# Two transformer layers: linear attention with routed experts, banded attention with DFT mixing

A Trainium2 kernel in raw Bass, and a series of changes to it. Each change is traced through the code, then its result is given.

Each of the 8 batches passes through layer 0 (causal linear attention, 160 routed experts and one shared expert) and layer 1 (banded attention and a DFT-based mixing matrix). `run_batches` runs one iteration per batch; its 81 steps feed expert pairs through PE, scalar and vector, while `banded(i - 1, s)` finishes the previous batch and `linear(i + 1, s)` prepares the next one. At step `s` the tanh goes to `tb`, vector forms the activation in `ub`, `gated` multiplies the previous step's activation by its gates into `hb`, and `down` accumulates into `yp`. The three banks of `side` serve all the attention work in turn, and SP loads `xin` and stores `osb`. Beyond each queue's own order, ordering between and within engines comes from semaphores with running counts, plus `drain` on vector and gpsimd.

## The inputs

The reference program's inputs, by name, type and shape:

~~~text
L0_attn_hidden_states: float32 [8, 512, 128]
L0_attn_w_q: float32 [32, 128]
L0_attn_w_k: float32 [32, 128]
L0_attn_w_v: float32 [32, 128]
L0_attn_w_o: float32 [128, 32]
L0_attn_gate: float32 [1]
L0_attn_memory: float32 [32, 32]
L0_attn_memory_norm: float32 [32]
L0_ffn_router_w: float32 [160, 128]
L0_ffn_expert_bias: float32 [160]
L0_ffn_w_gate: float32 [160, 64, 128]
L0_ffn_w_down: float32 [160, 128, 64]
L0_ffn_w_gate_shared: float32 [64, 128]
L0_ffn_w_down_shared: float32 [128, 64]
L1_attn_Wq: float32 [128, 128]
L1_attn_bq: float32 [128]
L1_attn_Wk: float32 [128, 128]
L1_attn_bk: float32 [128]
L1_attn_Wv: float32 [128, 128]
L1_attn_bv: float32 [128]
L1_attn_Wo: float32 [128, 128]
L1_attn_bo: float32 [128]
L1_ffn_w_freq_real: float32 [128, 128]
L1_ffn_w_freq_imag: float32 [128, 128]
L1_ffn_bias: float32 [128]
~~~

## The kernel

This version passes the check below.

~~~python
from contextlib import ExitStack
import numpy as np
import concourse.bass as bass
from concourse import mybir
F32 = mybir.dt.float32
BF16 = mybir.dt.bfloat16
ALU = mybir.AluOpType
ACT = mybir.ActivationFunctionType
AX = mybir.AxisListType
NB, SEQ, H = 8, 512, 128
P = 128
NT = SEQ // P
DM = 32
NE, INTER = 160, 64
NP = NE // 2
NJ = NP + 1
GE = 32
NG = NE // GE
PPG = GE // 2
NH, HD = 16, 8
HALF = 64
WIN = P + 2 * HALF
NU = NT * NH // 2
LN_EPS, EPS, GATE_EPS = 1e-5, 1e-6, 1e-9
ROUTED_SCALE = 2.5
SAT = 16.64
BIG = 1e30
PACK_A = [("ident", P), ("wq0", DM), ("wk0", DM), ("wv0", DM), ("causal", P), ("router", NE), ("ebias", 2 * NE),
          ("gate", 1), ("mhalf", NT), ("eps", NT), ("wo0", P), ("mem", DM), ("norm", 1), ("normrow", DM)]
PACK_B = [("wq", P), ("wk", P), ("wv", P), ("wo", P), ("band", WIN), ("bv", P), ("bo", P), ("fbias", P), ("bq", 1),
          ("bk", 1), ("headmask", 4), ("cos", P), ("sin", P), ("nsin", P), ("fr", P), ("fi", P), ("wgs", INTER),
          ("wds", P)]
def columns(pack):
    at, out = 0, {}
    for name, width in pack:
        out[name] = (at, at + width)
        at += width
    return out, at
COL_A, WIDTH_A = columns(PACK_A)
COL_B, WIDTH_B = columns(PACK_B)
Y_BACK, LN3_B, T3, QKV, V4, UNITS = 0, 2, 3, 4, 6, 7
POST = UNITS + NU + 3
PROJ, LN4_B, T4, FFN = POST + 1, POST + 3, POST + 4, POST + 5
LN1_A, LN1_B, T1, QKV0 = POST, POST + 2, POST + 3, POST + 6
CAUSAL, NUM, TCOMB, OPROJ = QKV0 + 4, QKV0 + 6, QKV0 + 8, QKV0 + 9
LN2_B, T2, ROUTER = OPROJ + 2, OPROJ + 3, OPROJ + 4
TOPK, GATES, CT = ROUTER + 1, ROUTER + 3, 79
def run_batches(eng, prologue, iteration, epilogue):
    prologue()
    iteration(0, False, True)
    with eng.Fori(1, NB - 1) as i:
        iteration(i, True, True)
    iteration(NB - 1, True, False)
    epilogue()
def window(t):
    lo, hi = max(0, P * t - HALF), min(SEQ, P * t + P + HALF)
    return lo, hi, lo - (P * t - HALF)
def chunk(t, c):
    if t == 0 and c == 0:
        return HALF, HALF
    return c * P, HALF if (t == NT - 1 and c == 1) else P
def chunk_tokens(m):
    return max(0, P * m - HALF), min(SEQ, P * m + HALF)
def build(nc, x, pack_a, pack_b, pack_c, w_up, w_down, out):
    with ExitStack() as ctx:
        def sb(name, shape, dt=F32):
            return ctx.enter_context(nc.sbuf_tensor(name, shape, dt))
        def sem(name):
            return ctx.enter_context(nc.semaphore(name))
        zp = ctx.enter_context(nc.psum_tensor("zp", [P, 2, SEQ], F32))
        gp = ctx.enter_context(nc.psum_tensor("gp", [P, 2, SEQ], F32))
        yp = ctx.enter_context(nc.psum_tensor("yp", [P, SEQ], F32))
        side = ctx.enter_context(nc.psum_tensor("side", [P, 3, SEQ], F32))
        pa = sb("pa", [P, WIDTH_A])
        pb = sb("pb", [P, WIDTH_B])
        pc = sb("pc", [P, PPG * P + P], BF16)
        a = {n: pa[:, lo:hi] for n, (lo, hi) in COL_A.items()}
        c = {n: pb[:, lo:hi] for n, (lo, hi) in COL_B.items()}
        spread = pc[:, 0:PPG * P]
        identb = pc[:, PPG * P:]
        wup = sb("wup", [P, NE * INTER])
        wdn = sb("wdn", [P, NP, P])
        sg_gate = sb("sg_gate", [P, 4])
        flag = sb("flag", [P, 2])
        memn = sb("memn", [DM, DM + 1])
        wds = sb("wds", [INTER, P])
        rT = sb("rT", [P, 2, P])
        ffn = sb("ffn", [P, P])
        x2Tn, x2Tc = sb("x2Tn", [P, SEQ]), sb("x2Tc", [P, SEQ])
        cTn, cTc = sb("cTn", [P, NG, SEQ], BF16), sb("cTc", [P, NG, SEQ], BF16)
        tb = sb("tb", [P, 2, SEQ])
        ub = sb("ub", [P, 3, SEQ])
        hb = sb("hb", [P, 3, SEQ])
        ysb = sb("ysb", [P, SEQ])
        stats = [sb(f"stats{n}", [P, NT, 6]) for n in range(4)]
        mv = [sb(f"mv{n}", [P, NT, 2]) for n in range(4)]
        ve = [sb(f"ve{n}", [P, NT]) for n in range(4)]
        rstd = [sb(f"rstd{n}", [P, NT]) for n in range(4)]
        xh01, xh23 = sb("xh01", [P, NT, P]), sb("xh23", [P, NT, P])
        xh = [xh01, xh01, xh23, xh23]
        xin = sb("xin", [P, NT, P])
        x1n, x1c = sb("x1n", [P, NT, P]), sb("x1c", [P, NT, P])
        xT = sb("xT", [P, SEQ])
        x1T = x3T = xT
        low, sg = sb("low", [DM, 2, SEQ]), sb("sg", [DM, 2, SEQ])
        elu = low
        va0 = sb("va0", [P, NT, DM + 1])
        at_cols = [0, SEQ, SEQ + 3 * P, SEQ + 5 * P, SEQ + 6 * P]
        qm = sb("qm", [P, 4, SEQ])
        AT = qm[:, :, :].rearrange("p a b -> p (a b)")
        dn, rc = sb("dn", [P, 8]), sb("rc", [P, 8])
        cmA, cmB, comb = sb("cmA", [P, NT, DM]), sb("cmB", [P, NT, DM]), sb("comb", [P, NT, DM])
        cbT = sb("cbT", [DM, SEQ])
        lg, key, rep, ex = (sb(n, [P, NT, NE]) for n in ("lg", "key", "rep", "ex"))
        sel = rep
        ex1 = prob = wt = cw = ex
        r1 = lg
        top = sb("top", [P, NT, 8])
        tot = sb("tot", [P, 4, NT])
        parts = sb("parts", [P, NT, NG, 3, GE], BF16)
        x2, x2b, x3, x3b = (sb(n, [P, NT, P]) for n in ("x2", "x2b", "x3", "x3b"))
        kT = sb("kT", [P, SEQ])
        va = sb("va", [P, NT + 1, NH, HD + 1])
        sm = sb("sm", [P, 2, 2, WIN])
        pr = sm
        mn = sb("mn", [P, 2, 2])
        pT = sb("pT", [P, 2, 4, P])
        rd = sb("rd", [P, NH])
        cx = sb("cx", [P, NT, P])
        cxT = sb("cxT", [P, SEQ])
        x4T = cxT
        osb = sb("osb", [P, NT, P])
        s_a, s_b, s_c, s_x, s_out = sem("s_a"), sem("s_b"), sem("s_c"), sem("s_x"), sem("s_out")
        s_w = [sem(f"s_w{g}") for g in range(NG)]
        s_gate, s_memn, s_rT, s_wds = sem("s_gate"), sem("s_memn"), sem("s_rT"), sem("s_wds")
        s_f1, s_f2, s_ffnw, s_ones = sem("s_f1"), sem("s_f2"), sem("s_ffnw"), sem("s_ones")
        s_z, s_t, s_u, s_g, s_h, s_y = (sem(n) for n in ("s_z", "s_t", "s_u", "s_g", "s_h", "s_y"))
        s_ysb, s_x2Tc, s_cTc, s_x1c = sem("s_ysb"), sem("s_x2Tc"), sem("s_cTc"), sem("s_x1c")
        s_var = [sem(f"s_var{n}") for n in range(4)]
        s_rstd = [sem(f"s_rstd{n}") for n in range(4)]
        s_xh = [sem(f"s_xh{n}") for n in range(4)]
        (f_T1, f_qk0, f_v0, f_num, f_Tcomb, f_oproj, f_T2, f_router, f_cT) = (
            sem(n) for n in ("f_T1", "f_qk0", "f_v0", "f_num", "f_Tcomb", "f_oproj", "f_T2", "f_router", "f_cT"))
        (f_Ty, f_T3, f_q, f_k, f_v, f_v4, f_Tctx, f_proj, f_T4, f_ffn) = (
            sem(n) for n in ("f_Ty", "f_T3", "f_q", "f_k", "f_v", "f_v4", "f_Tctx", "f_proj", "f_T4", "f_ffn"))
        (s_x1T, s_low, s_elu, s_sg, s_v0, s_comb, s_cbT, s_x1, s_x2T, s_lg, s_ex, s_prob, s_wt, s_sc,
         s_parts) = (sem(n) for n in (
             "s_x1T", "s_low", "s_elu", "s_sg", "s_v0", "s_comb", "s_cbT", "s_x1", "s_x2T", "s_lg", "s_ex",
             "s_prob", "s_wt", "s_sc", "s_parts"))
        (s_x2, s_x2b, s_x3T, s_qm, s_kT, s_v, s_v4, s_cxT, s_x3, s_x3b, s_x4T, s_o) = (sem(n) for n in (
            "s_x2", "s_x2b", "s_x3T", "s_qm", "s_kT", "s_v", "s_v4", "s_cxT", "s_x3", "s_x3b", "s_x4T", "s_o"))
        f_AT, s_ATd, s_ATc, s_cT = sem("f_AT"), sem("s_ATd"), sem("s_ATc"), sem("s_cT")
        f_sc, s_sm, s_pr, f_pT, s_pT = sem("f_sc"), sem("s_sm"), sem("s_pr"), sem("f_pT"), sem("s_pT")
        f_pv, s_cx = sem("f_pv"), sem("s_cx")
        xv = x.rearrange("b (t p) h -> b p t h", p=P)
        ov = out.rearrange("b (t p) h -> b p t h", p=P)
        block = ctx.enter_context(nc.Block())
        @block.sync
        def _(sp):
            def load_x(b):
                sp.wait_ge(s_x1, b)
                sp.dma_start(xin[:, :, :], xv[b]).then_inc(s_x, 16)
            load_x(0)
            sp.dma_start(pa[:, :], pack_a).then_inc(s_a, 16)
            sp.dma_start(pc[:, :], pack_c).then_inc(s_c, 16)
            for g in range(NG):
                sp.dma_start(wup[:, g * GE * INTER:(g + 1) * GE * INTER],
                             w_up[:, g * GE * INTER:(g + 1) * GE * INTER]).then_inc(s_w[g], 16)
                sp.dma_start(wdn[:, g * PPG:(g + 1) * PPG, :], w_down[:, g * PPG:(g + 1) * PPG, :]).then_inc(s_w[g], 16)
                if g == 0:
                    sp.dma_start(pb[:, :], pack_b).then_inc(s_b, 16)
            def iteration(i, before, after):
                if after:
                    load_x(i + 1)
                if before:
                    sp.wait_ge(s_o, i)
                    sp.dma_start(ov[i - 1], osb[:, :, :]).then_inc(s_out, 16)
            def epilogue():
                sp.wait_ge(s_o, NB)
                sp.dma_start(ov[NB - 1], osb[:, :, :]).then_inc(s_out, 16)
                sp.wait_ge(s_out, 16 * NB)
            run_batches(sp, lambda: None, iteration, epilogue)
        @block.tensor
        def _(pe):
            def transposes(bank, src):
                for t in range(NT):
                    last = pe.transpose(side[:, bank, t * P:(t + 1) * P], src(t), a["ident"])
                return last
            def setup():
                pe.wait_ge(s_b, 16)
                for k, (p1, p2, s2) in enumerate((("fr", "fi", "sin"), ("fi", "fr", "nsin"))):
                    pe.matmul(side[:, 1 + k, 0:P], c[p1], c["cos"], start=True, stop=False)
                    last = pe.matmul(side[:, 1 + k, 0:P], c[p2], c[s2], start=False, stop=True)
                last.then_inc(s_f1, 1)
                pe.wait_ge(s_rT, 1)
                pe.matmul(side[:, 1, 0:P], rT[:, 0, :], c["cos"], start=True, stop=False)
                pe.matmul(side[:, 1, 0:P], rT[:, 1, :], c["nsin"], start=False, stop=True).then_inc(s_f2, 1)
                pe.wait_ge(s_ffnw, 1)
            def l0_T1(b, before):
                pe.wait_ge(s_xh[0], b + 1)
                pe.wait_ge(s_cT, 3 * b)
                if before:
                    pe.wait_ge(s_cx, NT * (b - 1))
                transposes(2, lambda t: xh[0][:, t, :]).then_inc(f_T1, 1)
            def l0_qkv(b, before):
                pe.wait_ge(s_x1T, b + 1)
                if before:
                    pe.wait_ge(s_x4T, b - 1)
                    pe.wait_ge(s_o, b - 1)
                pe.matmul(side[0:DM, 0, :], a["wq0"], x1T[:, :], start=True, stop=True)
                pe.matmul(side[0:DM, 1, :], a["wk0"], x1T[:, :], start=True, stop=True).then_inc(f_qk0, 1)
                for t in range(NT):
                    last = pe.matmul(side[:, 2, t * DM:(t + 1) * DM], x1T[:, t * P:(t + 1) * P], a["wv0"],
                                     start=True, stop=True)
                last.then_inc(f_v0, 1)
            def l0_causal(b):
                pe.wait_ge(s_sg, b + 1)
                pe.wait_ge(s_v0, b + 1)
                for bank, kts in enumerate(((0,), (1,), (2, 3))):
                    for kt in kts:
                        at = at_cols[kt] - at_cols[kts[0]]
                        n = SEQ - kt * P
                        last = pe.matmul(side[:, bank, at:at + n], sg[:, 1, kt * P:(kt + 1) * P], sg[:, 0, kt * P:],
                                         start=True, stop=True)
                    last.then_inc(f_AT, 1)
            def l0_num(b):
                pe.wait_ge(s_ATc, 3 * b + 3)
                pe.wait_ge(s_ATd, 4 * b + 4)
                w = DM + 1
                for qt in range(NT):
                    for kt in range(qt + 1):
                        at = at_cols[kt] + (qt - kt) * P
                        pe.matmul(side[:, 0, qt * w:(qt + 1) * w], AT[:, at:at + P], va0[:, kt, :],
                                  start=(kt == 0), stop=(kt == qt))
                for qt in range(NT):
                    last = pe.matmul(side[:, 0, (NT + qt) * w:(NT + qt + 1) * w], sg[:, 0, qt * P:(qt + 1) * P],
                                     memn[:, :], start=True, stop=True)
                last.then_inc(f_num, 1)
            def l0_Tcomb(b):
                pe.wait_ge(s_comb, b + 1)
                for t in range(NT):
                    last = pe.transpose(side[0:DM, 1, t * P:(t + 1) * P], comb[:, t, :], a["ident"])
                last.then_inc(f_Tcomb, 1)
            def l0_oproj(b):
                pe.wait_ge(s_cbT, b + 1)
                for t in range(NT):
                    last = pe.matmul(side[:, 2, t * P:(t + 1) * P], cbT[:, t * P:(t + 1) * P], a["wo0"][0:DM],
                                     start=True, stop=True)
                last.then_inc(f_oproj, 1)
            def l0_T2(b):
                pe.wait_ge(s_xh[1], b + 1)
                transposes(0, lambda t: xh[1][:, t, :]).then_inc(f_T2, 1)
            def l0_router(b):
                pe.wait_ge(s_x2T, b + 1)
                for t in range(NT):
                    last = pe.matmul(side[:, 1 + t // 2, (t % 2) * NE:(t % 2 + 1) * NE], x2Tn[:, t * P:(t + 1) * P],
                                     a["router"], start=True, stop=True)
                last.then_inc(f_router, 1)
            def l0_cT(b):
                pe.wait_ge(s_parts, b + 1)
                pe.wait_ge(s_lg, b + 1)
                for g in range(NG):
                    bank = side[:, g // 2, :].bitcast(BF16)
                    for t in range(NT):
                        at = (g % 2) * SEQ + t * P
                        last = pe.transpose(bank[0:3 * GE, at:at + P],
                                            parts[:, t, g, :, :].rearrange("p k e -> p (k e)"), identb)
                    if g % 2 or g == NG - 1:
                        last.then_inc(f_cT, 1)
            def l1_Ty(b, gates):
                pe.wait_ge(s_ysb, b + 1)
                pe.wait_ge(s_cT, 3 * gates)
                pe.wait_ge(s_o, b)
                transposes(0, lambda t: ysb[:, t * P:(t + 1) * P]).then_inc(f_Ty, 1)
            def l1_T3(b):
                pe.wait_ge(s_xh[2], b + 1)
                transposes(1, lambda t: xh[2][:, t, :]).then_inc(f_T3, 1)
            def l1_qkv(b):
                pe.wait_ge(s_x3T, b + 1)
                pe.matmul(side[:, 0, :], c["wq"], x3T[:, :], start=True, stop=True).then_inc(f_q, 1)
                pe.matmul(side[:, 2, :], c["wk"], x3T[:, :], start=True, stop=True).then_inc(f_k, 1)
                for m in range(NT):
                    lo, hi = chunk_tokens(m)
                    last = pe.matmul(side[0:hi - lo, 1, m * P:(m + 1) * P], x3T[:, lo:hi], c["wv"],
                                     start=True, stop=True)
                last.then_inc(f_v, 1)
            def l1_v4(b):
                pe.wait_ge(s_kT, b + 1)
                lo, hi = chunk_tokens(NT)
                pe.matmul(side[0:hi - lo, 2, 0:P], x3T[:, lo:hi], c["wv"], start=True, stop=True).then_inc(f_v4, 1)
            def scores(b, w):
                t, hp = w // (NH // 2), w % (NH // 2)
                lo, hi, off = window(t)
                if w == 0:
                    pe.wait_ge(s_qm, b + 1)
                else:
                    pe.wait_ge(s_sm, NU * b + w)
                for k in range(2):
                    r, j = (2 * hp + k) // 4, (2 * hp + k) % 4
                    last = pe.matmul(side[:, 0, k * WIN + off:k * WIN + off + hi - lo],
                                     qm[32 * r:32 * r + 32, j, t * P:(t + 1) * P], kT[32 * r:32 * r + 32, lo:hi],
                                     start=True, stop=True)
                last.then_inc(f_sc, 1)
            def turn_probs(b, w):
                t = w // (NH // 2)
                pe.wait_ge(s_pr, NU * b + w + 1)
                if w == 0:
                    pe.wait_ge(s_v, b + 1)
                else:
                    pe.wait_ge(s_pT, NU * b + w)
                for k in range(2):
                    for cc in ((1, 0) if t == 0 else (0, 1)):
                        col, rows = chunk(t, cc)
                        last = pe.transpose(side[0:rows, 1, (2 * k + cc) * P:(2 * k + cc + 1) * P],
                                            pr[:, w % 2, k, col:col + rows], a["ident"])
                last.then_inc(f_pT, 1)
            def context(b, w):
                t, hp = w // (NH // 2), w % (NH // 2)
                pe.wait_ge(s_pT, NU * b + w + 1)
                if w == 0:
                    pe.wait_ge(s_v4, b + 1)
                elif hp == 0:
                    pe.wait_ge(s_cx, NT * b + t)
                for k in range(2):
                    h = 2 * hp + k
                    for cc in range(2):
                        _, rows = chunk(t, cc)
                        last = pe.matmul(side[:, 2, h * (HD + 1):(h + 1) * (HD + 1)], pT[0:rows, w % 2, 2 * k + cc, :],
                                         va[0:rows, t + cc, h, :], start=(cc == 0), stop=(cc == 1))
                if hp == NH // 2 - 1:
                    last.then_inc(f_pv, 1)
            def l1_Tctx(b):
                pe.wait_ge(s_cx, NT * b + NT)
                pe.wait_ge(s_sm, NU * b + NU)
                transposes(0, lambda t: cx[:, t, :]).then_inc(f_Tctx, 1)
            def project(f_sem, srcT, w):
                for t in range(NT):
                    last = pe.matmul(side[:, 1, t * P:(t + 1) * P], srcT[:, t * P:(t + 1) * P], w, start=True, stop=True)
                last.then_inc(f_sem, 1)
            def l1_proj(b):
                pe.wait_ge(s_cxT, b + 1)
                pe.wait_ge(s_pT, NU * b + NU)
                project(f_proj, cxT, c["wo"])
            def l1_T4(b):
                pe.wait_ge(s_xh[3], b + 1)
                transposes(0, lambda t: xh[3][:, t, :]).then_inc(f_T4, 1)
            def l1_ffn(b):
                pe.wait_ge(s_x4T, b + 1)
                pe.wait_ge(s_x3, b + 1)
                project(f_ffn, x4T, ffn[:, :])
            def up(i, j):
                if j == 0:
                    pe.wait_ge(s_x2Tc, i + 1)
                pe.wait_ge(s_u, NJ * i + max(0, j - 1))
                if j < NP:
                    pe.matmul(zp[:, j % 2, :], wup[:, j * P:(j + 1) * P], x2Tc[:, :], start=True, stop=True).then_inc(s_z, 1)
                else:
                    pe.matmul(zp[0:INTER, j % 2, :], c["wgs"], x2Tc[:, :], start=True, stop=True).then_inc(s_z, 1)
            def gates(i, j):
                if j == 0:
                    pe.wait_ge(s_cTc, i + 1)
                pe.wait_ge(s_h, NP * i + max(0, j - 1))
                g, u = j // PPG, j % PPG
                pe.matmul(gp[:, j % 2, :], spread[0:3 * GE, u * P:(u + 1) * P], cTc[0:3 * GE, g, :],
                          start=True, stop=True).then_inc(s_g, 1)
            def down(i, j):
                if j == 0:
                    pe.wait_ge(s_ysb, i)
                if j < NP:
                    pe.wait_ge(s_h, NP * i + j + 1)
                    pe.matmul(yp[:, :], wdn[:, j, :], hb[:, j % 3, :], start=(j == 0), stop=False).then_inc(s_y, 1)
                else:
                    pe.wait_ge(s_u, NJ * i + j + 1)
                    pe.matmul(yp[:, :], wds[:, :], ub[0:INTER, j % 3, :], start=False, stop=True).then_inc(s_y, 1)
            def banded(b, s, g):
                w = s - UNITS
                if s == Y_BACK:
                    l1_Ty(b, g)
                if s == T3:
                    l1_T3(b)
                if s == QKV:
                    l1_qkv(b)
                if s == V4:
                    l1_v4(b)
                if 0 <= w < NU:
                    scores(b, w)
                if 0 <= w - 1 < NU:
                    turn_probs(b, w - 1)
                if 0 <= w - 2 < NU:
                    context(b, w - 2)
                if s == POST:
                    l1_Tctx(b)
                if s == PROJ:
                    l1_proj(b)
                if s == T4:
                    l1_T4(b)
                if s == FFN:
                    l1_ffn(b)
            def linear(b, s, before):
                if s == T1:
                    l0_T1(b, before)
                if s == QKV0:
                    l0_qkv(b, before)
                if s == CAUSAL:
                    l0_causal(b)
                if s == NUM:
                    l0_num(b)
                if s == TCOMB:
                    l0_Tcomb(b)
                if s == OPROJ:
                    l0_oproj(b)
                if s == T2:
                    l0_T2(b)
                if s == ROUTER:
                    l0_router(b)
                if s == CT:
                    l0_cT(b)
            def iteration(i, before, after):
                for s in range(NJ + 2):
                    if s < NJ:
                        if s % PPG == 0 and isinstance(i, int) and i == 0 and s < NP:
                            pe.wait_ge(s_w[s // PPG], 32)
                        up(i, s)
                    if s < NP:
                        gates(i, s)
                    if before:
                        banded(i - 1, s, i + 1)
                    if after:
                        linear(i + 1, s, before)
                    if s >= 2:
                        down(i, s - 2)
            def prologue():
                pe.wait_ge(s_a, 16)
                pe.wait_ge(s_c, 16)
                setup()
                pe.wait_ge(s_memn, 1)
                pe.wait_ge(s_ones, 2)
                for s in range(NJ):
                    linear(0, s, False)
                pe.wait_ge(s_wds, 1)
            def epilogue():
                for s in range(NJ):
                    banded(NB - 1, s, NB)
            run_batches(pe, prologue, iteration, epilogue)
        @block.scalar
        def _(act):
            def setup():
                act.wait_ge(s_a, 16)
                act.activation(sg_gate[:, 0:1], a["gate"], ACT.Exp, scale=-1.0).then_inc(s_gate, 1)
                act.wait_ge(s_f1, 1)
                act.activation(rT[:, :, :], side[:, 1:3, 0:P], ACT.Copy).then_inc(s_rT, 1)
                act.wait_ge(s_f2, 1)
                act.activation(ffn[:, :], side[:, 1, 0:P], ACT.Copy, scale=1.0 / H).then_inc(s_ffnw, 1)
            def out_of_psum(dst, bank, full, value, done):
                act.wait_ge(full, value)
                act.activation(dst, side[:, bank, :], ACT.Copy).then_inc(done, 1)
            def linear(b, s):
                if s == T1:
                    out_of_psum(x1T[:, :], 2, f_T1, b + 1, s_x1T)
                if s == QKV0:
                    act.wait_ge(f_v0, b + 1)
                    act.activation(va0[:, :, 0:DM], side[:, 2, 0:NT * DM].rearrange("p (t e) -> p t e", t=NT),
                                   ACT.Copy).then_inc(s_v0, 1)
                if s == QKV0 + 1:
                    act.wait_ge(s_low, b + 1)
                    act.activation(elu[:, :, :], low[:, :, :], ACT.Exp).then_inc(s_elu, 1)
                if s == CAUSAL:
                    for bank, kt in enumerate((0, 1, 2)):
                        act.wait_ge(s_ATd, 4 * b + (1, 2, 4)[bank])
                        act.activation(AT[:, at_cols[kt] + P:at_cols[kt + 1]],
                                       side[:, bank, P:SEQ - kt * P], ACT.Copy).then_inc(s_ATc, 1)
                if s == TCOMB:
                    act.wait_ge(f_Tcomb, b + 1)
                    act.activation(cbT[:, :], side[0:DM, 1, :], ACT.Copy).then_inc(s_cbT, 1)
                if s == T2:
                    out_of_psum(x2Tn[:, :], 0, f_T2, b + 1, s_x2T)
                if s == TOPK:
                    act.wait_ge(s_lg, b + 1)
                    act.activation(ex[:, :, :], lg[:, :, :], ACT.Exp, scale=-1.0).then_inc(s_ex, 1)
                if s == CT:
                    act.wait_ge(s_cTc, b)
                    for k in range(3):
                        act.wait_ge(f_cT, 3 * b + k + 1)
                        n = 2 if k < 2 else 1
                        act.activation(cTn[0:3 * GE, 2 * k:2 * k + n, :].rearrange("p g t -> p (g t)"),
                                       side[0:3 * GE, k, :].bitcast(BF16)[:, 0:n * SEQ], ACT.Copy).then_inc(s_cT, 1)
            def banded(b, s):
                w = s - UNITS
                if s == T3:
                    out_of_psum(x3T[:, :], 1, f_T3, b + 1, s_x3T)
                if s == QKV:
                    act.wait_ge(f_k, b + 1)
                    act.activation(kT[:, :], side[:, 2, :], ACT.Identity, bias=c["bk"]).then_inc(s_kT, 1)
                if 0 <= w < NU:
                    exps(b, w)
                if 0 <= w - 1 < NU:
                    probs(b, w - 1)
                if s == POST:
                    out_of_psum(cxT[:, :], 0, f_Tctx, b + 1, s_cxT)
                if s == T4:
                    out_of_psum(x4T[:, :], 0, f_T4, b + 1, s_x4T)
            def exps(b, w):
                lo, hi, off = window(w // (NH // 2))
                act.wait_ge(s_sm, NU * b + w + 1)
                for k in range(2):
                    last = act.activation(pr[:, w % 2, k, off:off + hi - lo], sm[:, w % 2, k, off:off + hi - lo],
                                          ACT.Exp, scale=-1.0, bias=mn[:, w % 2, k:k + 1])
                last.then_inc(s_pr, 1)
            def probs(b, w):
                t = w // (NH // 2)
                act.wait_ge(f_pT, NU * b + w + 1)
                src = side[:, 1, :].rearrange("p (k q) -> p k q", k=4)
                if 0 < t < NT - 1:
                    act.activation(pT[:, w % 2, :, :], src, ACT.Copy).then_inc(s_pT, 1)
                    return
                for cc in range(2):
                    _, rows = chunk(t, cc)
                    last = act.activation(pT[0:rows, w % 2, cc::2, :], src[0:rows, cc::2, :], ACT.Copy)
                last.then_inc(s_pT, 1)
            def iteration(i, before, after):
                for s in range(NJ):
                    if s == 0:
                        if before:
                            act.wait_ge(s_z, NJ * i)
                        act.wait_ge(s_x2T, i + 1)
                        act.activation(x2Tc[:, :], x2Tn[:, :], ACT.Copy).then_inc(s_x2Tc, 1)
                        if before:
                            act.wait_ge(s_y, NJ * i)
                            act.activation(ysb[:, :], yp[:, :], ACT.Copy).then_inc(s_ysb, 1)
                    n = P if s < NP else INTER
                    act.wait_ge(s_z, NJ * i + s + 1)
                    act.wait_ge(s_u, NJ * i + max(0, s - 1))
                    act.activation(tb[0:n, s % 2, :], zp[0:n, s % 2, :], ACT.Tanh, scale=0.5).then_inc(s_t, 1)
                    if s == Y_BACK + 1:
                        act.wait_ge(s_x2, i)
                        act.wait_ge(s_x1, i + 1)
                        act.activation(x1c[:, :, :], x1n[:, :, :], ACT.Copy).then_inc(s_x1c, 1)
                    if before:
                        banded(i - 1, s)
                    if after:
                        linear(i + 1, s)
            def prologue():
                setup()
                for s in range(NJ):
                    linear(0, s)
            def epilogue():
                act.wait_ge(s_y, NJ * NB)
                act.activation(ysb[:, :], yp[:, :], ACT.Copy).then_inc(s_ysb, 1)
                for s in range(NJ):
                    banded(NB - 1, s)
            run_batches(act, prologue, iteration, epilogue)
        @block.vector
        def _(dve):
            def link(ins, wait=True):
                if wait:
                    dve.drain()
            def setup():
                dve.memset(va0[:, :, DM:DM + 1], 1.0).then_inc(s_ones, 1)
                dve.memset(va[:, :, :, HD:HD + 1], 1.0).then_inc(s_ones, 1)
                dve.wait_ge(s_a, 16)
                dve.wait_ge(s_gate, 1)
                link(dve.tensor_scalar(sg_gate[:, 1:2], sg_gate[:, 0:1], 1.0, None, ALU.add))
                link(dve.reciprocal(sg_gate[:, 2:3], sg_gate[:, 1:2]))
                link(dve.tensor_scalar(sg_gate[:, 3:4], sg_gate[:, 2:3], -1.0, 1.0, ALU.mult, ALU.add))
                link(dve.tensor_reduce(flag[:, 0:1], a["normrow"], AX.X, ALU.add))
                link(dve.tensor_scalar(flag[:, 1:2], flag[:, 0:1], EPS, None, ALU.is_ge))
                link(dve.tensor_scalar(memn[:, 0:DM], a["mem"][0:DM], sg_gate[0:DM, 2:3], flag[0:DM, 1:2],
                                       ALU.mult, ALU.mult))
                dve.tensor_copy(memn[:, DM:DM + 1], a["norm"][0:DM]).then_inc(s_memn, 1)
            def late_setup():
                dve.wait_ge(s_b, 16)
                dve.tensor_scalar(wds[:, :], c["wds"][0:INTER], 0.5, None, ALU.mult).then_inc(s_wds, 1)
            def norm_stats(n, src, b):
                for t in range(NT):
                    link(dve.bn_stats(stats[n][:, t, :], src[:, t, :]), wait=(t == NT - 1))
                for t in range(NT):
                    last = dve.bn_aggr(mv[n][:, t, :], stats[n][:, t, :])
                last.then_inc(s_var[n], 1)
            def norm_apply(n, src, b):
                dve.wait_ge(s_rstd[n], b + 1)
                for t in range(NT):
                    last = dve.tensor_scalar(xh[n][:, t, :], src[:, t, :], mv[n][:, t, 0:1], rstd[n][:, t:t + 1],
                                             ALU.subtract, ALU.mult)
                last.then_inc(s_xh[n], 1)
            def tiles(ap):
                return ap.rearrange("p (t e) -> p t e", t=NT)
            def linear(b, s):
                if s == LN1_A:
                    dve.wait_ge(s_x, 16 * b + 16)
                    norm_stats(0, xin, b)
                if s == LN1_B:
                    norm_apply(0, xin, b)
                if s == QKV0:
                    dve.wait_ge(f_qk0, b + 1)
                    dve.tensor_scalar(low[:, :, :], side[0:DM, 0:2, :], 0.0, None, ALU.min).then_inc(s_low, 1)
                if s == QKV0 + 2:
                    dve.wait_ge(s_elu, b + 1)
                    dve.scalar_tensor_tensor(sg[:, :, :], side[0:DM, 0:2, :], 0.0, elu[:, :, :], ALU.max,
                                             ALU.add).then_inc(s_sg, 1)
                if s == CAUSAL:
                    for bank, kt in ((0, 0), (1, 1), (2, 2), (2, 3)):
                        dve.wait_ge(f_AT, 3 * b + bank + 1)
                        at = 2 * P if kt == 3 else 0
                        dve.tensor_tensor(AT[:, at_cols[kt]:at_cols[kt] + P], side[:, bank, at:at + P], a["causal"],
                                          ALU.mult).then_inc(s_ATd, 1)
                if s == NUM:
                    dve.wait_ge(f_num, b + 1)
                    v = side[:, 0, 0:8 * (DM + 1)].rearrange("p (m e) -> p m e", m=8)
                    link(dve.tensor_scalar(dn[:, :].unsqueeze(2), v[:, :, DM:DM + 1], EPS, None, ALU.max))
                    link(dve.reciprocal(rc[:, :], dn[:, :]))
                    link(dve.tensor_scalar(rc[:, 0:NT], rc[:, 0:NT], sg_gate[:, 3:4], None, ALU.mult))
                    for dst, lo in ((cmA, 0), (cmB, NT)):
                        link(dve.tensor_tensor(dst[:, :, :], v[:, lo:lo + NT, 0:DM],
                                               rc[:, lo:lo + NT].unsqueeze(2).to_broadcast([P, NT, DM]), ALU.mult),
                             wait=(lo == NT))
                    dve.tensor_tensor(comb[:, :, :], cmA[:, :, :], cmB[:, :, :], ALU.add).then_inc(s_comb, 1)
                if s == OPROJ:
                    dve.wait_ge(f_oproj, b + 1)
                    dve.wait_ge(s_x1c, b)
                    dve.tensor_tensor(x1n[:, :, :], tiles(side[:, 2, :]), xin[:, :, :], ALU.add).then_inc(s_x1, 1)
                    dve.wait_ge(s_x1, b + 1)
                    norm_stats(1, x1n, b)
                if s == LN2_B:
                    norm_apply(1, x1n, b)
                if s == ROUTER:
                    dve.wait_ge(f_router, b + 1)
                    dve.tensor_tensor(lg[:, :, :].rearrange("p (u v) e -> p u (v e)", u=2), side[:, 1:3, 0:2 * NE],
                                      a["ebias"].unsqueeze(1).to_broadcast([P, 2, 2 * NE]), ALU.add).then_inc(s_lg, 1)
                    dve.wait_ge(s_lg, b + 1)
                    link(dve.tensor_scalar(key[:, :, :], lg[:, :, :], SAT, -87.0, ALU.min, ALU.max))
                if s == TOPK:
                    for t in range(NT):
                        link(dve.max(top[:, t, :], key[:, t, :]), wait=(t == NT - 1))
                    for t in range(NT):
                        link(dve.match_replace(rep[:, t, :], top[:, t, :], key[:, t, :], -BIG), wait=(t == NT - 1))
                if s == TOPK + 1:
                    dve.wait_ge(s_ex, b + 1)
                    dve.tensor_scalar(ex1[:, :, :], ex[:, :, :], 1.0, None, ALU.add)
                    link(dve.tensor_tensor(sel[:, :, :], rep[:, :, :], key[:, :, :], ALU.not_equal))
                    dve.reciprocal(prob[:, :, :], ex1[:, :, :]).then_inc(s_prob, 1)
                if s == GATES:
                    dve.wait_ge(s_wt, b + 1)
                    link(dve.tensor_reduce(tot[:, 0, :], wt[:, :, :], AX.X, ALU.add))
                    link(dve.tensor_scalar(tot[:, 1, :], tot[:, 0, :], GATE_EPS, None, ALU.add))
                    link(dve.reciprocal(tot[:, 2, :], tot[:, 1, :]))
                    dve.tensor_scalar(tot[:, 3, :], tot[:, 2, :], ROUTED_SCALE / 2, None, ALU.mult).then_inc(s_sc, 1)
            def banded(b, s):
                w = s - UNITS
                if s == Y_BACK:
                    dve.wait_ge(f_Ty, b + 1)
                    dve.wait_ge(s_x1c, b + 1)
                    dve.tensor_tensor(x2[:, :, :], tiles(side[:, 0, :]), x1c[:, :, :], ALU.add).then_inc(s_x2, 1)
                    dve.wait_ge(s_x2, b + 1)
                    norm_stats(2, x2, b)
                if s == LN3_B:
                    norm_apply(2, x2, b)
                if s == QKV:
                    dve.wait_ge(f_q, b + 1)
                    for j in range(4):
                        last = dve.tensor_scalar(qm[:, j, :], side[:, 0, :], c["bq"], c["headmask"][:, j:j + 1],
                                                 ALU.add, ALU.mult)
                    last.then_inc(s_qm, 1)
                if s == QKV + 1:
                    dve.wait_ge(f_v, b + 1)
                    for m in range(NT):
                        last = values(m, 1, m * P)
                    last.then_inc(s_v, 1)
                if s == V4:
                    dve.wait_ge(f_v4, b + 1)
                    values(NT, 2, 0).then_inc(s_v4, 1)
                if 0 <= w < NU:
                    masked(b, w)
                if w >= 2 and (w - 2) % (NH // 2) == NH // 2 - 1 and w - 2 < NU:
                    t = (w - 2) // (NH // 2)
                    dve.wait_ge(f_pv, NT * b + t + 1)
                    v = side[:, 2, 0:NH * (HD + 1)].rearrange("p (h e) -> p h e", h=NH)
                    link(dve.reciprocal(rd[:, :].unsqueeze(2), v[:, :, HD:HD + 1]))
                    dve.tensor_tensor(cx[:, t, :].rearrange("p (h e) -> p h e", h=NH), v[:, :, 0:HD],
                                      rd[:, :].unsqueeze(2).to_broadcast([P, NH, HD]), ALU.mult).then_inc(s_cx, 1)
                if s == PROJ:
                    dve.wait_ge(f_proj, b + 1)
                    dve.wait_ge(s_x2b, b + 1)
                    dve.tensor_tensor(x3[:, :, :], tiles(side[:, 1, :]), x2b[:, :, :], ALU.add).then_inc(s_x3, 1)
                    dve.wait_ge(s_x3, b + 1)
                    norm_stats(3, x3, b)
                if s == LN4_B:
                    norm_apply(3, x3, b)
                if s == FFN:
                    dve.wait_ge(f_ffn, b + 1)
                    dve.wait_ge(s_x3b, b + 1)
                    dve.wait_ge(s_out, 16 * b)
                    dve.tensor_tensor(osb[:, :, :], tiles(side[:, 1, :]), x3b[:, :, :], ALU.add).then_inc(s_o, 1)
            def values(m, bank, at):
                lo, hi = chunk_tokens(m)
                n = hi - lo
                return dve.tensor_tensor(va[0:n, m, :, 0:HD],
                                         side[0:n, bank, at:at + P].rearrange("p (h e) -> p h e", h=NH),
                                         c["bv"][0:n].rearrange("p (h e) -> p h e", h=NH), ALU.add)
            def wait_scores(b, w):
                dve.wait_ge(f_sc, NU * b + w + 1)
                dve.wait_ge(f_pT, NU * b + max(0, w - 1))
            def masked(b, w):
                lo, hi, off = window(w // (NH // 2))
                n = hi - lo
                for k in range(2):
                    last = dve.tensor_tensor_reduce(sm[:, w % 2, k, off:off + n],
                                                    side[:, 0, k * WIN + off:k * WIN + off + n],
                                                    c["band"][:, off:off + n], 1.0, 3e38, ALU.add, ALU.min,
                                                    mn[:, w % 2, k:k + 1])
                last.then_inc(s_sm, 1)
            def gated(i, j):
                dve.wait_ge(s_g, NP * i + j + 1)
                dve.wait_ge(s_u, NJ * i + j + 1)
                if j >= 3:
                    dve.wait_ge(s_y, NJ * i + j - 2)
                dve.tensor_tensor(hb[:, j % 3, :], gp[:, j % 2, :], ub[:, j % 3, :], ALU.mult).then_inc(s_h, 1)
            def iteration(i, before, after):
                for s in range(NJ + 1):
                    if s == 0:
                        dve.wait_ge(s_cT, 3 * i + 3)
                        dve.wait_ge(s_g, NP * i)
                        dve.tensor_copy(cTc[0:3 * GE, :, :], cTn[0:3 * GE, :, :]).then_inc(s_cTc, 1)
                    if s < NJ:
                        n = P if s < NP else INTER
                        dve.wait_ge(s_t, NJ * i + s + 1)
                        if s == 0:
                            dve.wait_ge(s_y, NJ * i)
                        dve.wait_ge(s_h, NP * i + max(0, s - 2))
                        dve.scalar_tensor_tensor(ub[0:n, s % 3, :], tb[0:n, s % 2, :], 1.0, zp[0:n, s % 2, :],
                                                 ALU.add, ALU.mult).then_inc(s_u, 1)
                    if before and 0 <= s - UNITS < NU:
                        wait_scores(i - 1, s - UNITS)
                    if 1 <= s <= NP:
                        gated(i, s - 1)
                    if before and s < NJ:
                        banded(i - 1, s)
                    if after and s < NJ:
                        linear(i + 1, s)
            def prologue():
                setup()
                for s in range(NJ):
                    linear(0, s)
                late_setup()
            def epilogue():
                for s in range(NJ):
                    if 0 <= s - UNITS < NU:
                        wait_scores(NB - 1, s - UNITS)
                    banded(NB - 1, s)
            run_batches(dve, prologue, iteration, epilogue)
        @block.gpsimd
        def _(pool):
            def inverse_root(n, b):
                pool.wait_ge(s_var[n], b + 1)
                pool.tensor_tensor(ve[n][:, :].unsqueeze(2), mv[n][:, :, 1:2], a["eps"].unsqueeze(2), ALU.add)
                pool.drain()
                pool.tensor_tensor(rstd[n][:, :], ve[n][:, :], a["mhalf"], ALU.pow).then_inc(s_rstd[n], 1)
            def linear(b, s):
                if s == LN1_A:
                    inverse_root(0, b)
                if s == OPROJ:
                    inverse_root(1, b)
                if s == TOPK + 1:
                    pool.wait_ge(s_prob, b + 1)
                    pool.tensor_tensor(wt[:, :, :], prob[:, :, :], sel[:, :, :], ALU.mult).then_inc(s_wt, 1)
                if s == GATES:
                    pool.wait_ge(s_sc, b + 1)
                    pool.tensor_tensor(cw[:, :, :], wt[:, :, :], tot[:, 3, :].unsqueeze(2).to_broadcast([P, NT, NE]),
                                       ALU.mult)
                    pool.drain()
                    grouped = lambda v: v[:, :, :].rearrange("p t (g e) -> p t g e", g=NG)
                    pool.tensor_copy(parts[:, :, :, 0, :], grouped(cw))
                    pool.drain()
                    pool.tensor_tensor(grouped(r1), grouped(cw), parts[:, :, :, 0, :], ALU.subtract)
                    pool.drain()
                    pool.tensor_copy(parts[:, :, :, 1, :], grouped(r1))
                    pool.drain()
                    pool.tensor_tensor(parts[:, :, :, 2, :], grouped(r1), parts[:, :, :, 1, :],
                                       ALU.subtract).then_inc(s_parts, 1)
            def banded(b, s):
                bias = lambda n: c[n].unsqueeze(1).to_broadcast([P, NT, P])
                if s == Y_BACK:
                    inverse_root(2, b)
                    pool.tensor_tensor(x2b[:, :, :], x2[:, :, :], bias("bo"), ALU.add).then_inc(s_x2b, 1)
                if s == PROJ:
                    inverse_root(3, b)
                    pool.tensor_tensor(x3b[:, :, :], x3[:, :, :], bias("fbias"), ALU.add).then_inc(s_x3b, 1)
            def iteration(i, before, after):
                for s in range(NJ):
                    if before:
                        banded(i - 1, s)
                    if after:
                        linear(i + 1, s)
            def prologue():
                pool.wait_ge(s_a, 16)
                for s in range(NJ):
                    linear(0, s)
                pool.wait_ge(s_b, 16)
            def epilogue():
                for s in range(NJ):
                    banded(NB - 1, s)
            run_batches(pool, prologue, iteration, epilogue)
def packed(pack, parts):
    cols, width = columns(pack)
    out = np.zeros((P, width), np.float32)
    for name, (lo, hi) in cols.items():
        out[:parts[name].shape[0], lo:hi] = parts[name]
    return out
def shape_constants():
    k = np.arange(P)
    angle = 2 * np.pi * ((k[:, None] * k[None, :]) % P) / P
    col = np.arange(WIN)
    part = (k % 32) // HD
    spread = np.zeros((P, PPG * P), np.float32)
    for row in range(3 * GE):
        for_expert = row % GE
        spread[row, for_expert * INTER:(for_expert + 1) * INTER] = 1.0
    return {
        "ident": np.eye(P), "causal": (k[None, :] >= k[:, None]).astype(np.float32), "mhalf": np.full((P, NT), -0.5),
        "eps": np.full((P, NT), LN_EPS),
        "band": np.where((col[None, :] >= k[:, None]) & (col[None, :] <= k[:, None] + 2 * HALF), 0.0, BIG),
        "headmask": np.where(part[:, None] == np.arange(4)[None, :], -1.0 / np.sqrt(HD), 0.0),
        "cos": np.cos(angle), "sin": np.sin(angle), "nsin": -np.sin(angle),
    }, spread
def kernel(L0_attn_hidden_states, L0_attn_w_q, L0_attn_w_k, L0_attn_w_v, L0_attn_w_o, L0_attn_gate, L0_attn_memory,
           L0_attn_memory_norm, L0_ffn_router_w, L0_ffn_expert_bias, L0_ffn_w_gate, L0_ffn_w_down,
           L0_ffn_w_gate_shared, L0_ffn_w_down_shared, L1_attn_Wq, L1_attn_bq, L1_attn_Wk, L1_attn_bk, L1_attn_Wv,
           L1_attn_bv, L1_attn_Wo, L1_attn_bo, L1_ffn_w_freq_real, L1_ffn_w_freq_imag, L1_ffn_bias):
    import ml_dtypes
    import concourse.bacc as bacc
    from concourse.bass_utils import run_bass_kernel_spmd
    const, spread = shape_constants()
    rows = lambda v, n=P: np.broadcast_to(np.asarray(v)[None, :], (n, np.asarray(v).shape[0]))
    T = lambda v: np.asarray(v).T
    col = lambda v: np.asarray(v)[:, None]
    bias2 = np.concatenate([np.asarray(L0_ffn_expert_bias)] * 2)
    in_a = packed(PACK_A, {
        **const, "wq0": T(L0_attn_w_q), "wk0": T(L0_attn_w_k), "wv0": T(L0_attn_w_v), "router": T(L0_ffn_router_w),
        "ebias": rows(bias2), "gate": rows(L0_attn_gate), "wo0": T(L0_attn_w_o), "mem": np.asarray(L0_attn_memory),
        "norm": col(L0_attn_memory_norm), "normrow": rows(L0_attn_memory_norm)})
    in_b = packed(PACK_B, {
        **const, "wq": T(L1_attn_Wq), "wk": T(L1_attn_Wk), "wv": T(L1_attn_Wv), "wo": T(L1_attn_Wo),
        "bv": rows(L1_attn_bv), "bo": rows(L1_attn_bo), "fbias": rows(L1_ffn_bias), "bq": col(L1_attn_bq),
        "bk": col(L1_attn_bk), "fr": np.asarray(L1_ffn_w_freq_real), "fi": np.asarray(L1_ffn_w_freq_imag),
        "wgs": T(L0_ffn_w_gate_shared), "wds": T(L0_ffn_w_down_shared)})
    in_c = np.concatenate([spread, np.eye(P, dtype=np.float32)], axis=1).astype(ml_dtypes.bfloat16)
    up = np.ascontiguousarray(np.asarray(L0_ffn_w_gate).transpose(2, 0, 1).reshape(H, NE * INTER))
    down = np.ascontiguousarray(
        np.asarray(L0_ffn_w_down).reshape(NP, 2, H, INTER).transpose(1, 3, 0, 2).reshape(P, NP, H))
    nc = bacc.Bacc("TRN2", target_bir_lowering=False, num_devices=1)
    arrays = {"in_x": np.ascontiguousarray(L0_attn_hidden_states), "in_a": in_a, "in_b": in_b, "in_c": in_c,
              "in_up": up, "in_down": down}
    aps = [nc.dram_tensor(n, v.shape, mybir.dt.from_np(v.dtype), kind="ExternalInput").ap() for n, v in arrays.items()]
    out = nc.dram_tensor("out_y", (NB, SEQ, H), F32, kind="ExternalOutput").ap()
    build(nc, *aps, out)
    r = run_bass_kernel_spmd(nc, [arrays], core_ids=[0])
    return r.results[0]["out_y"]
~~~

## The check

Each version is built for the chip and then run in the instruction-level simulator with its race detector on. The run must end, and the outputs must be finite and agree with the reference within bounds. A version can fail by a data race (a PSUM bank conflict among them), a semaphore race, a deadlock, NaN or inf, wrong values, a read of memory that it has not written, or a refusal by the build. The simulator fills memory that was never written with NaN and refuses most reads of bytes that still belong to an earlier tile.

## Change 1, to the kernel above

~~~diff
--- before.py
+++ after.py
@@ -270,7 +270,8 @@
             def l1_Ty(b, gates):
                 pe.wait_ge(s_ysb, b + 1)
                 pe.wait_ge(s_cT, 3 * gates)
-                pe.wait_ge(s_o, b)
+                if isinstance(b, int) and b == NB - 1:
+                    pe.wait_ge(s_o, b)
                 transposes(0, lambda t: ysb[:, t * P:(t + 1) * P]).then_inc(f_Ty, 1)
             def l1_T3(b):
                 pe.wait_ge(s_xh[2], b + 1)
@@ -688,7 +689,6 @@
                 if s == FFN:
                     dve.wait_ge(f_ffn, b + 1)
                     dve.wait_ge(s_x3b, b + 1)
-                    dve.wait_ge(s_out, 16 * b)
                     dve.tensor_tensor(osb[:, :, :], tiles(side[:, 1, :]), x3b[:, :, :], ALU.add).then_inc(s_o, 1)
             def values(m, bank, at):
                 lo, hi = chunk_tokens(m)
@@ -698,7 +698,8 @@
                                          c["bv"][0:n].rearrange("p (h e) -> p h e", h=NH), ALU.add)
             def wait_scores(b, w):
                 dve.wait_ge(f_sc, NU * b + w + 1)
-                dve.wait_ge(f_pT, NU * b + max(0, w - 1))
+                if w >= 2:
+                    dve.wait_ge(f_pT, NU * b + w - 1)
             def masked(b, w):
                 lo, hi, off = window(w // (NH // 2))
                 n = hi - lo
~~~

The change keeps the `s_o` wait in `l1_Ty` only for the last batch, deletes the `s_out` wait ahead of the `osb` write, and skips the `f_pT` wait in `wait_scores` for the first two units. Two things are to be checked: whether each `osb` write stays ordered behind the DMA storing the previous batch, and whether `l1_Ty` overwrites `side` only after its earlier readers finish.

In iteration `i` SP issues `load_x(i + 1)`, then the store of batch `i - 1`. Vector writes that batch into `osb` at step `FFN` = 47. With the `s_out` wait deleted, an indirect order remains: at `LN1_A` = 42, `dve.wait_ge(s_x, 16 * b + 16)` waits for `load_x(i + 1)`, queued behind the store of batch `i - 2`. Both use all 16 engines, and the Trainium skill's page "DMA: Bandwidth & Descriptors" says a later completion on an engine's queue means the earlier transfer has finished reading. Iterations 1 to 6 are covered.

`iteration(NB - 1, True, False)` has `after` false, so iteration 7 has neither `load_x` nor `LN1_A`. The store of batch 5 went out in iteration 6 behind `load_x(7)`, the last load. Vector's write of batch 6 is therefore unordered against it. The epilogue's write of batch 7 has the same gap, later.

In `l1_Ty`, `s_cT` covers the gate transposes' readers. `l0_qkv(b + 1)` in iteration `b` already waited `s_o` >= `b` (batch 0 needs no such wait), and batch 7 keeps its wait. That place holds; the `osb` write races the store.

Verdict: it fails with a data race.

Result: the version failed with a data race.

~~~text
RaceCondition: Single-core race (core 0)
WRITE(osb) without proper synchronization with prior op READ(osb) that updates s_out to 96, but this WRITE only waited on s_out >= 80. The prior op is SDMA packets on HWDGE queue of SP (qSPDynamicHW) engines 0,1,2,3,4,5,6,7,8,9,10,11,12,13,14,15 (#26 on engine 0).
Prior Instruction I-89 :  SP DMACopy out=[dt.float32@out_y_set:R[SP_tmp_87][[128, 128], [16384, 4], [1, 128]], R64[SP_bcreg1_lo:SP_bcreg1_hi]] in=[dt.float32@osb_set:[[512, 128], [128, 4], [1, 128]], R64[SP_bcreg1_lo:SP_bcreg1_hi]] queue=qSPDynamicHW mode=Copy oob_is_err=True cce_op=AluOpType.bypass single_packet=False ant_dge_precooked=True  update:S[s_out]+=16
[cut]
~~~

## Change 2, to the kernel above

~~~diff
--- before.py
+++ after.py
@@ -713,7 +713,7 @@
                 dve.wait_ge(s_u, NJ * i + j + 1)
                 if j >= 3:
                     dve.wait_ge(s_y, NJ * i + j - 2)
-                dve.tensor_tensor(hb[:, j % 3, :], gp[:, j % 2, :], ub[:, j % 3, :], ALU.mult).then_inc(s_h, 1)
+                dve.tensor_tensor(hb[:, j % 3, :], gp[:, j % 2, :], ub[:, j % 2, :], ALU.mult).then_inc(s_h, 1)
             def iteration(i, before, after):
                 for s in range(NJ + 1):
                     if s == 0:
~~~

The change makes `gated` read its `ub` operand at index `j % 2`, while the `scalar_tensor_tensor` that fills `ub` still writes at `s % 3`. Two things are to be checked: whether the `ub` slot `gated` reads holds the values of its own step `j`, and whether the `s_u` and `s_h` waits order the accesses to that slot.

The producer writes `ub[0:n, s % 3, :]` at step `s`, and the same step then runs `gated(i, s - 1)`. For `j` = 0 and `j` = 1 the two indices agree. At step 3 the producer fills slot 3 % 3 = 0, and `gated(i, 2)` then reads slot 2 % 2 = 0. Step 2's values lie in slot 2, so `gated` would multiply step 3's activations by step 2's gates.

In batch 0, `dve.wait_ge(s_u, NJ * i + j + 1)` asks for three increments at `j` = 2, those of steps 0, 1 and 2. Step 3's write is the fourth, so the read follows it on vector's queue with no wait for it. The Trainium skill's page "VectorE: DVE Perf Modes" says the gap between two Vector instructions does not make a read-after-write safe.

The `s_h` wait fails as well: at step 6 it asks for four products, while `gated(i, 4)`, the fifth, read the slot 0 being overwritten. Step 3 of batch 0 comes first, ahead of any comparison of values, and there the read of `ub` races the write.

Verdict: it fails with a data race.

Result: the version failed with a data race.

~~~text
RaceCondition: Single-core race (core 0)
READ(ub) without proper synchronization with prior op WRITE(ub) which is DVE instruction #71, but this READ is only synchronized with DVE instructions through #69.
Prior Instruction I-5496 : DVE TensorScalarPtr wait:S[s_h]>=1 out=[dt.float32@ub_set:[[1536, 128], [1, 512]]] in=[dt.float32@tb_set+512:[[1024, 128], [1, 512]], 1, dt.float32@zp_set+512:[[1024, 128], [1, 512]]] op0=AluOpType.add reverse0=False op1=AluOpType.mult reverse1=False apply_transpose=False is_tensor_scalar_addr=False is_scalar_tensor_tensor=True is_tensor_tensor_scan=False negate_second_output=False  update:S[s_u]++1
[cut]
~~~

## Change 3, to the kernel above

~~~diff
--- before.py
+++ after.py
@@ -702,6 +702,9 @@
             def masked(b, w):
                 lo, hi, off = window(w // (NH // 2))
                 n = hi - lo
+                dve.wait_ge(f_sc, NU * b + w + 1)
+                dve.wait_ge(f_pT, NU * b + max(0, w - 1))
+                dve.wait_ge(s_b, 16)
                 for k in range(2):
                     last = dve.tensor_tensor_reduce(sm[:, w % 2, k, off:off + n],
                                                     side[:, 0, k * WIN + off:k * WIN + off + n],
@@ -713,7 +716,7 @@
                 dve.wait_ge(s_u, NJ * i + j + 1)
                 if j >= 3:
                     dve.wait_ge(s_y, NJ * i + j - 2)
-                dve.tensor_tensor(hb[:, j % 3, :], gp[:, j % 2, :], ub[:, j % 3, :], ALU.mult).then_inc(s_h, 1)
+                dve.tensor_tensor(hb[:, j % 3, :], gp[:, j % 2, :], ub[:, j % 2, :], ALU.mult).then_inc(s_h, 1)
             def iteration(i, before, after):
                 for s in range(NJ + 1):
                     if s == 0:
@@ -725,11 +728,8 @@
                         dve.wait_ge(s_t, NJ * i + s + 1)
                         if s == 0:
                             dve.wait_ge(s_y, NJ * i)
-                        dve.wait_ge(s_h, NP * i + max(0, s - 2))
-                        dve.scalar_tensor_tensor(ub[0:n, s % 3, :], tb[0:n, s % 2, :], 1.0, zp[0:n, s % 2, :],
+                        dve.scalar_tensor_tensor(ub[0:n, s % 2, :], tb[0:n, s % 2, :], 1.0, zp[0:n, s % 2, :],
                                                  ALU.add, ALU.mult).then_inc(s_u, 1)
-                    if before and 0 <= s - UNITS < NU:
-                        wait_scores(i - 1, s - UNITS)
                     if 1 <= s <= NP:
                         gated(i, s - 1)
                     if before and s < NJ:
~~~

The change indexes `ub` modulo two in `gated` and its producer, drops the producer's `s_h` wait, and moves the score waits into `masked`. Two things are to be checked: whether each `ub` write follows the `gated` read of that slot's previous contents without the `s_h` wait, and whether the shared-expert matmul in `down` reads the slot that step `NP` wrote.

In batch 0, step 0 writes slot 0 of `ub`, step 1 writes slot 1 and runs `gated(0, 0)`, which reads slot 0, and step 2 writes slot 0 again as the next vector instruction. Ahead of that write stands `dve.wait_ge(s_t, NJ * i + s + 1)`, asking for 3. Scalar's third tanh waits for `s_u` >= 1 and for the third `s_z`, and `up(0, 2)` behind that `s_z` waits for `s_u` >= 1 too. Both reach back only to step 0's `ub` write. `gated(0, 0)` reports on `s_h`, and PE first waits for one `s_h` in `gates(0, 2)`, issued after `up(0, 2)`. The race detector does not take queue order alone as an order between them, so step 2's write races the read.

Step `NP` = 80 writes slot 80 % 2 = 0, while `down` still reads `ub[0:INTER, j % 3, :]`, slot 2, which the producer now never fills. That second fault would feed unwritten memory to the matmul, on a chip too. It comes at step 82, so the race at step 2 is met first. The score waits in `masked` keep their counts ahead of the `side` reads.

Verdict: it fails with a data race.

Result: the version failed with a data race.

~~~text
RaceCondition: Single-core race (core 0)
WRITE(ub) without proper synchronization with prior op READ(ub) which is DVE instruction #68, but this WRITE is only synchronized with DVE instructions through #66.
Prior Instruction I-5485 : DVE TensorTensor wait:S[s_u]>=1 out=[dt.float32@hb_set:[[1536, 128], [1, 512]]] in=[dt.float32@gp_set:[[1024, 128], [1, 512]], dt.float32@ub_set:[[1536, 128], [1, 512]]] op=AluOpType.mult  update:S[s_h]++1
[cut]
~~~

## Change 4, to the kernel above

~~~diff
--- before.py
+++ after.py
@@ -270,7 +270,8 @@
             def l1_Ty(b, gates):
                 pe.wait_ge(s_ysb, b + 1)
                 pe.wait_ge(s_cT, 3 * gates)
-                pe.wait_ge(s_o, b)
+                if isinstance(b, int) and b == NB - 1:
+                    pe.wait_ge(s_o, b)
                 transposes(0, lambda t: ysb[:, t * P:(t + 1) * P]).then_inc(f_Ty, 1)
             def l1_T3(b):
                 pe.wait_ge(s_xh[2], b + 1)
@@ -688,7 +689,6 @@
                 if s == FFN:
                     dve.wait_ge(f_ffn, b + 1)
                     dve.wait_ge(s_x3b, b + 1)
-                    dve.wait_ge(s_out, 16 * b)
                     dve.tensor_tensor(osb[:, :, :], tiles(side[:, 1, :]), x3b[:, :, :], ALU.add).then_inc(s_o, 1)
             def values(m, bank, at):
                 lo, hi = chunk_tokens(m)
@@ -698,7 +698,8 @@
                                          c["bv"][0:n].rearrange("p (h e) -> p h e", h=NH), ALU.add)
             def wait_scores(b, w):
                 dve.wait_ge(f_sc, NU * b + w + 1)
-                dve.wait_ge(f_pT, NU * b + max(0, w - 1))
+                if w >= 2:
+                    dve.wait_ge(f_pT, NU * b + w - 1)
             def masked(b, w):
                 lo, hi, off = window(w // (NH // 2))
                 n = hi - lo
@@ -736,6 +737,8 @@
                         banded(i - 1, s)
                     if after and s < NJ:
                         linear(i + 1, s)
+                if before:
+                    dve.wait_ge(s_out, 16 * i)
             def prologue():
                 setup()
                 for s in range(NJ):
~~~

The change limits the `s_o` wait in `l1_Ty` to the last batch, drops an `f_pT` wait for the first two units, and moves the `s_out` wait to the end of vector's `iteration`. Two things are to be checked: whether `sm` is rewritten at those units only after the previous batch's transposes read it, and whether every `osb` write follows the store of the batch before.

`masked` writes `sm` slot `w % 2`, so units 0 and 1 of batch `b` replace units 30 and 31 of batch `b - 1`, which `turn_probs` reads through the alias `pr`. `context(b - 1, 31)` waits for all 32 `s_pT` increments of that batch, and scalar posts each after its `f_pT` wait. Its `f_pv` increment therefore follows every transpose. Vector waited for it at step 40 of the previous iteration, in `dve.wait_ge(f_pv, NT * b + t + 1)`, so both slots are free. From unit 2 on the `f_pT` count is unchanged.

Vector writes batch `i - 1` into `osb` at step 47 of iteration `i`, and SP stores it after `sp.wait_ge(s_o, i)`. The new `dve.wait_ge(s_out, 16 * i)` covers `i` stores, through batch `i - 1`, before iteration `i + 1` writes batch `i`; iteration 7 waits for 112 before the epilogue. SP's preceding `load_x(i + 1)` needs `s_x1` >= `i + 1`, reached in iteration `i - 1` or the prologue, so no circle forms.

For `l1_Ty`, `l0_qkv(b + 1)` in iteration `b` already waited for `s_o` >= `b` (batch 0 needs no such wait), and batch 7 keeps its own wait.

Verdict: it passes the check.

Result: the version passed the check.
